# Attention phase re-pipelined: batched q/k norm roots through Sqrt, SBUF copy of q/k, longer stage lags, and PE warm-up matmuls

A Trainium2 kernel in raw Bass, reviewed for correctness before it was run.

## The reference

~~~python
import numpy as np
import jax
import jax.numpy as jnp
def _softmax(x, axis=-1):
    return jax.nn.softmax(x, axis=axis)
def _gelu(x):
    return jax.nn.gelu(x, approximate=True)
def _silu(x):
    return jax.nn.silu(x)
def _sigmoid(x):
    return jax.nn.sigmoid(x)
def _layernorm(x, axis=-1, eps=1e-05):
    m = jnp.mean(x, axis=axis, keepdims=True)
    v = jnp.var(x, axis=axis, keepdims=True)
    return (x - m) / jnp.sqrt(v + eps)
def _scatter_add(tgt, idx, src, axis=0):
    return tgt.at[idx].add(src)
def _segment_sum(src, seg, n):
    return jax.ops.segment_sum(src, seg, n)
kernel_name = 'mk_cond_resid_d2_seqx_r8_415984'
def setup_inputs(seed: int=0):
    np.random.seed(seed)
    _w = jnp.asarray
    def _rec_inputs():
        import jax
        import jax.numpy as jnp
        _rk = jax.random.key(seed)
        x = -1.394e-06 + 0.9999 * jax.random.normal(jax.random.fold_in(_rk, 1), (32, 32, 256), jnp.float32)
        _lenS = 32 - jax.random.randint(jax.random.fold_in(_rk, 7), (32,), 0, max(1, 32 // 4) + 1, jnp.int32)
        _lenS2 = 32 - jax.random.randint(jax.random.fold_in(_rk, 8), (32,), 0, max(1, 32 // 4) + 1, jnp.int32)
        cond_2048 = -0.00499425 + 1.0058 * jax.random.normal(jax.random.fold_in(_rk, 11), (32, 256), jnp.float32)
        return (x, cond_2048)
    x, cond_2048 = _rec_inputs()
    def _L0_cond_setup():
        import jax, jax.numpy as jnp
        import numpy as np
        B, T, D = (16, 128, 256)
        key = jax.random.key(seed)
        k0, k1, k2, k3 = jax.random.split(key, 4)
        scale = 1.0 / np.sqrt(D)
        return {'initial_state': jax.random.normal(k0, (B, D), jnp.float32), 'inputs': jax.random.normal(k1, (B, T, D), jnp.float32), 'W_ih': jax.random.normal(k2, (D, 3 * D), jnp.float32) * scale, 'W_hh': jax.random.normal(k3, (D, 3 * D), jnp.float32) * scale, 'b_ih': jnp.zeros((3 * D,), jnp.float32), 'b_hh': jnp.zeros((3 * D,), jnp.float32)}
    _L0_cond_all = _L0_cond_setup()
    _L0_cond_in = {k: v for k, v in _L0_cond_all.items() if k in ('W_ih', 'W_hh', 'b_ih', 'b_hh')}
    del _L0_cond_all
    def _L1_cond_setup():
        import jax, jax.numpy as jnp
        import numpy as np
        HEADS = 16
        EPS = 1e-06
        def _rms_norm(x, g):
            xf = x.astype(jnp.float32)
            y = xf * jax.lax.rsqrt(jnp.mean(xf * xf, axis=-1, keepdims=True) + EPS)
            return y.astype(x.dtype) * g
        key = jax.random.key(seed)
        ks = jax.random.split(key, 6)
        b, n, dim, emb_dim = (4, 256, 256, 256)
        d_head = dim // HEADS
        return {'x': jax.random.normal(ks[0], (b, n, dim), jnp.float32), 'emb': jax.random.normal(ks[1], (b, 1, emb_dim), jnp.float32), 'W_emb': jax.random.normal(ks[2], (emb_dim, 2 * dim), jnp.float32) * emb_dim ** (-0.5), 'b_emb': jnp.zeros((2 * dim,), jnp.float32), 'g_norm': jnp.ones((dim,), jnp.float32), 'W_qkv': jax.random.normal(ks[3], (dim, 3 * dim), jnp.float32) * dim ** (-0.5), 'g_q': jnp.ones((d_head,), jnp.float32), 'g_k': jnp.ones((d_head,), jnp.float32), 'W_out': jax.random.normal(ks[4], (dim, dim), jnp.float32) * dim ** (-0.5)}
    _L1_cond_all = _L1_cond_setup()
    _L1_cond_in = {k: v for k, v in _L1_cond_all.items() if k in ('W_emb', 'b_emb', 'g_norm', 'W_qkv', 'g_q', 'g_k', 'W_out')}
    del _L1_cond_all
    return {'x': x, 'cond_2048': cond_2048, 'L0_cond_W_ih': _L0_cond_in['W_ih'], 'L0_cond_W_hh': _L0_cond_in['W_hh'], 'L0_cond_b_ih': _L0_cond_in['b_ih'], 'L0_cond_b_hh': _L0_cond_in['b_hh'], 'L1_cond_W_emb': _L1_cond_in['W_emb'], 'L1_cond_b_emb': _L1_cond_in['b_emb'], 'L1_cond_g_norm': _L1_cond_in['g_norm'], 'L1_cond_W_qkv': _L1_cond_in['W_qkv'], 'L1_cond_g_q': _L1_cond_in['g_q'], 'L1_cond_g_k': _L1_cond_in['g_k'], 'L1_cond_W_out': _L1_cond_in['W_out']}
def reference(x, cond_2048, L0_cond_W_ih, L0_cond_W_hh, L0_cond_b_ih, L0_cond_b_hh, L1_cond_W_emb, L1_cond_b_emb, L1_cond_g_norm, L1_cond_W_qkv, L1_cond_g_q, L1_cond_g_k, L1_cond_W_out):
    import jax
    import jax.numpy as jnp
    def _L0_cond_ref(initial_state, inputs, W_ih, W_hh, b_ih, b_hh):
        import jax, jax.numpy as jnp
        import numpy as np
        B, T, D = (16, 128, 256)
        def cell(h, x):
            gi = x @ W_ih + b_ih
            gh = h @ W_hh + b_hh
            i_r, i_z, i_n = jnp.split(gi, 3, axis=-1)
            h_r, h_z, h_n = jnp.split(gh, 3, axis=-1)
            r = jax.nn.sigmoid(i_r + h_r)
            z = jax.nn.sigmoid(i_z + h_z)
            n = jnp.tanh(i_n + r * h_n)
            h_new = (1.0 - z) * n + z * h
            return (h_new, h_new)
        xs = jnp.swapaxes(inputs, 0, 1)
        _, hs = jax.lax.scan(cell, initial_state, xs)
        return jnp.swapaxes(hs, 0, 1)
    def _L1_cond_ref(x, emb, W_emb, b_emb, g_norm, W_qkv, g_q, g_k, W_out):
        import jax, jax.numpy as jnp
        import numpy as np
        HEADS = 16
        EPS = 1e-06
        def _rms_norm(x, g):
            xf = x.astype(jnp.float32)
            y = xf * jax.lax.rsqrt(jnp.mean(xf * xf, axis=-1, keepdims=True) + EPS)
            return y.astype(x.dtype) * g
        b, n, dim = x.shape
        h = HEADS
        d = dim // h
        scale_shift = emb @ W_emb + b_emb
        scale, shift = jnp.split(scale_shift, 2, axis=-1)
        xn = _rms_norm(x, g_norm) * (1.0 + scale) + shift
        qkv = xn @ W_qkv
        qkv = qkv.reshape(b, n, 3, h, d)
        q, k, v = jnp.moveaxis(qkv, 2, 0)
        q = jnp.swapaxes(q, 1, 2)
        k = jnp.swapaxes(k, 1, 2)
        v = jnp.swapaxes(v, 1, 2)
        q = _rms_norm(q, g_q)
        k = _rms_norm(k, g_k)
        logits = jnp.einsum('bhqd,bhkd->bhqk', q, k) * d ** (-0.5)
        attn = jax.nn.softmax(logits, axis=-1)
        o = jnp.einsum('bhqk,bhkd->bhqd', attn, v)
        o = jnp.swapaxes(o, 1, 2).reshape(b, n, dim)
        return o + o @ W_out
    x = x + _L0_cond_ref(cond_2048, x, L0_cond_W_ih, L0_cond_W_hh, L0_cond_b_ih, L0_cond_b_hh)
    x = x + _L1_cond_ref(x, cond_2048[:, None, :], L1_cond_W_emb, L1_cond_b_emb, L1_cond_g_norm, L1_cond_W_qkv, L1_cond_g_q, L1_cond_g_k, L1_cond_W_out)
    return x
_drawn_inputs = setup_inputs
def setup_inputs(seed=0):
    import zlib
    import numpy as np
    out = dict(_drawn_inputs(seed))
    spreads = {'L0_cond_b_ih': (0.0, 0.1),
     'L0_cond_b_hh': (0.0, 0.1),
     'L1_cond_b_emb': (0.0, 0.1),
     'L1_cond_g_norm': (1.0, 0.2),
     'L1_cond_g_q': (1.0, 0.2),
     'L1_cond_g_k': (1.0, 0.582)}
    factors = {}
    for name, (base, spread) in spreads.items():
        noise = np.random.default_rng([zlib.crc32(name.encode()), seed]).standard_normal(out[name].shape)
        drawn = base * np.exp(spread * noise) if base else spread * noise
        out[name] = jnp.asarray(drawn.astype(out[name].dtype))
    for name, factor in factors.items():
        out[name] = (out[name] * factor).astype(out[name].dtype)
    return out
~~~

## The kernel before

This version passed the check below.

~~~python
from contextlib import ExitStack
import concourse.bass as bass
from concourse import mybir
F32 = mybir.dt.float32
BF16 = mybir.dt.bfloat16
ALU = mybir.AluOpType
ACT = mybir.ActivationFunctionType
AX = mybir.AxisListType
P = 128
B, T, D = 32, 32, 256
J = 4
C = D // J
A = D // P
G = 4
HEADS, DH = 16, 16
NT = B * T // P
BT = P // T
HC = P // DH
VW = BT * DH + BT
EPS = 1e-6
def build(nc, x, cond, w_ih, w_hh, b_ih, b_hh, w_emb, b_emb, g_norm, w_qkv, g_q, g_k, w_out, out, x1_dram):
    with ExitStack() as ctx:
        def sb(name, shape, dt=F32):
            return ctx.enter_context(nc.sbuf_tensor(name, shape, dt))
        def sem(name):
            return ctx.enter_context(nc.semaphore(name))
        X = sb("X", [P, T, C])
        Wih = sb("Wih", [P, A, 3 * D])
        Whh = sb("Whh", [P, A, 3 * D])
        Wemb = sb("Wemb", [P, A, 2 * D])
        Wqkv = sb("Wqkv", [P, A, 3 * D])
        Wout = sb("Wout", [P, A, D])
        bih = sb("bih", [1, 3 * D])
        bhh = sb("bhh", [1, 3 * D])
        bemb_jb = sb("bemb_jb", [P, 2, C])
        gnorm_jb = sb("gnorm_jb", [P, C])
        gq_p = sb("gq_p", [P, 1])
        gk_p = sb("gk_p", [P, 1])
        ident = sb("ident", [P, P])
        same_b = sb("same_b", [P, P])
        head_mask = sb("head_mask", [P, HC])
        ones3 = sb("ones3", [P, 32], BF16)
        bias3 = sb("bias3", [P, 4, D], BF16)
        bsum = sb("bsum", [1, 4, D])
        bhi = sb("bhi", [1, 4, D], BF16)
        blo = sb("blo", [1, 4, D])
        bmid = sb("bmid", [1, 4, D], BF16)
        eps_col = sb("eps_col", [P, 1])
        H = sb("H", [P, T + 1, C])
        hT = sb("hT", [P, 2, A, 32])
        xT = sb("xT", [P, 2, A, 32])
        r_sb = sb("r_sb", [P, C])
        z_sb = sb("z_sb", [P, C])
        n_sb = sb("n_sb", [P, C])
        rh = sb("rh", [P, C])
        npre = sb("npre", [P, C])
        zc = sb("zc", [P, C])
        zh = sb("zh", [P, C])
        u_sb = sb("u_sb", [P, C])
        X1 = sb("X1", [P, T, C])
        sq_junk = sb("sq_junk", [P, 2, C])
        ssq = sb("ssq", [P, T])
        ms = sb("ms", [P, T])
        half = sb("half", [P, T])
        rms = sb("rms", [P, T])
        gain = sb("gain", [P, C])
        shift = sb("shift", [P, C])
        y0 = sb("y0", [P, C])
        y = sb("y", [P, C])
        yT = sb("yT", [P, A, B, T])
        x1tok = sb("x1tok", [P, NT, D])
        sq = sb("sq", [P, 2 * D])
        qkss = sb("qkss", [P, 2 * HEADS])
        qkln = sb("qkln", [P, 2 * HEADS])
        qkr = sb("qkr", [P, 2 * HEADS])
        qkn = sb("qkn", [P, 2, 2 * D])
        qT = sb("qT", [P, 2, A, P])
        kT = sb("kT", [P, A, P])
        kblk = sb("kblk", [P, 2, A, HC, P])
        vblk = sb("vblk", [P, 3, HEADS, VW])
        mx = sb("mx", [P, HEADS])
        sm = sb("sm", [P, HEADS, T])
        ex = sb("ex", [P, HEADS * T])
        pT = sb("pT", [P, 2, HEADS * T])
        rden = sb("rden", [P, 4, BT])
        on = sb("on", [P, BT, 2, 2, DH])
        oT = sb("oT", [P, 2, A, BT, T])
        fin = sb("fin", [P, 2, D])
        banks = [ctx.enter_context(nc.psum_tensor(f"bank{i}", [P, 512], F32)) for i in range(8)]
        psA = [banks[0][:, 0:3 * C], banks[1][:, 0:3 * C]]
        psZ = [banks[2][:, 0:C], banks[3][:, 0:C]]
        psE = banks[7][:, 0:2 * C]
        psR = banks[6][:, 0:T]
        psQK = [banks[4], banks[5]]
        psV = banks[6]
        psT = banks[7]
        psS = [banks[0], banks[1]]
        psO = banks[2]
        psY = banks[3]
        d_cond, d_whh, d_wih, d_bias = sem("d_cond"), sem("d_whh"), sem("d_wih"), sem("d_bias")
        d_x = [sem(f"d_x{i}") for i in range(3)]
        d_emb, d_qkv, d_out_w, d_gqk = sem("d_emb"), sem("d_qkv"), sem("d_out_w"), sem("d_gqk")
        d_x1st, d_x1ld = sem("d_x1st"), sem("d_x1ld")
        d_res = [sem("d_res0"), sem("d_res1")]
        c_same, c_ident, c_mask, c_ones3, c_bias = (sem(s) for s in ("c_same", "c_ident", "c_mask", "c_ones3", "c_bias"))
        c_gk, c_wout, c_v = sem("c_gk"), sem("c_wout"), sem("c_v")
        p_A, p_Z = sem("p_A"), sem("p_Z")
        a_r, a_z, a_n = sem("a_r"), sem("a_z"), sem("a_n")
        v_rh, v_npre, v_zc, v_zh, v_u, v_h, v_hT, v_xT = (sem(s) for s in (
            "v_rh", "v_npre", "v_zc", "v_zh", "v_u", "v_h", "v_hT", "v_xT"))
        v_x1, a_ss, p_ss, v_ms, g_half, g_rms, v_y0, v_y, v_yT = (sem(s) for s in (
            "v_x1", "a_ss", "p_ss", "v_ms", "g_half", "g_rms", "v_y0", "v_y", "v_yT"))
        p_E, v_gs = sem("p_E"), sem("v_gs")
        p_qk, p_v, p_t, p_s, p_o, p_y = (sem(s) for s in ("p_qk", "p_v", "p_t", "p_s", "p_o", "p_y"))
        a_sq, a_ln, a_rr, a_q, a_k, a_kb, a_v, a_e = (sem(s) for s in (
            "a_sq", "a_ln", "a_rr", "a_q", "a_k", "a_kb", "a_v", "a_e"))
        v_ss, v_qkn, v_kb, v_mx, v_sm, v_pT, v_rd, v_on, v_oT, v_fin = (sem(s) for s in (
            "v_ss", "v_qkn", "v_kb", "v_mx", "v_sm", "v_pT", "v_rd", "v_on", "v_oT", "v_fin"))
        x_jb = x.rearrange("b t (j c) -> j b t c", j=J)
        x1_jb = x1_dram.rearrange("b t (j c) -> j b t c", j=J)
        cond_jb = cond.rearrange("b (j c) -> j b c", j=J)
        x1_tok = x1_dram.rearrange("(n b) t d -> (b t) n d", n=NT)
        out_tok = out.rearrange("(n b) t d -> n (b t) d", n=NT)
        def rows_T(w):
            return w.rearrange("(j a i) n -> a j i n", a=A, i=32)
        XCUT = [0, 4, 12, T]
        block = ctx.enter_context(nc.Block())
        @block.sync
        def _(sp):
            for j in range(J):
                sp.dma_start(H[32 * j:32 * j + 32, 0, :], cond_jb[j]).then_inc(d_cond, 16)
            for a in range(A):
                sp.dma_start(Whh[:, a, :], rows_T(w_hh)[a]).then_inc(d_whh, 16)
            for a in range(A):
                sp.dma_start(Wemb[:, a, :], rows_T(w_emb)[a]).then_inc(d_emb, 16)
            for j in range(J):
                jb = slice(32 * j, 32 * j + 32)
                sp.dma_start(gnorm_jb[jb, :], g_norm.rearrange("(j o c) -> j o c", j=J, o=1)[j].broadcast_to([32, C])).then_inc(d_emb, 16)
                sp.dma_start(bemb_jb[jb, :, :],
                             b_emb.rearrange("(s j o c) -> j o s c", j=J, s=2, o=1)[j].broadcast_to([32, 2, C])).then_inc(d_emb, 16)
            for a in range(A):
                sp.dma_start(Wqkv[:, a, :], rows_T(w_qkv)[a]).then_inc(d_qkv, 16)
                sp.dma_start(Wout[:, a, :], w_out[P * a:P * a + P, :]).then_inc(d_out_w, 16)
            for h in range(HC):
                sp.dma_start(gq_p[DH * h:DH * h + DH, :], g_q.rearrange("(d o) -> d o", o=1)).then_inc(d_gqk, 16)
                sp.dma_start(gk_p[DH * h:DH * h + DH, :], g_k.rearrange("(d o) -> d o", o=1)).then_inc(d_gqk, 16)
            for q in range(T // 8):
                sp.wait_ge(v_x1, 8 * q + 8)
                for j in range(J):
                    sp.dma_start(x1_jb[j][:, 8 * q:8 * q + 8, :], X1[32 * j:32 * j + 32, 8 * q:8 * q + 8, :]).then_inc(d_x1st, 16)
            sp.wait_ge(d_x1st, 16 * J * (T // 8))
            sp.dma_start(x1tok[:, :, :], x1_tok).then_inc(d_x1ld, 16)
            for n in range(NT):
                sp.wait_ge(v_fin, n + 1)
                sp.dma_start(out_tok[n], fin[:, n % 2, :]).then_inc(d_res[n % 2], 16)
            for k in range(2):
                sp.wait_ge(d_res[k], 16 * (NT // 2))
        @block.gpsimd
        def _(pool):
            pool.memset(ones3[:, :], 0.0).then_inc(c_ones3, 1)
            pool.wait_ge(c_ones3, 1)
            for r in range(3):
                pool.memset(ones3[32 * r:32 * r + 1, :], 1.0).then_inc(c_ones3, 1)
                pool.wait_ge(c_ones3, 2 + r)
            pool.memset(half[:, :], -0.5).then_inc(g_half, 1)
            pool.memset(eps_col[:, :], EPS).then_inc(g_half, 1)
            pool.wait_ge(g_half, 2)
            pool.memset(same_b[:, :], 0.0).then_inc(c_same, 1)
            for k in range(J):
                pool.wait_ge(c_same, 1 + k)
                v = same_b[:, :].rearrange("p (j b) -> p j b", j=J)
                pool.affine_select(out=v, in_=v, compare_op=ALU.not_equal, fill=1.0, base=-32 * k,
                                   pattern=[[0, J], [-1, 32]], channel_multiplier=1).then_inc(c_same, 1)
            pool.wait_ge(c_same, 1 + J)
            pool.memset(ident[:, :], 0.0).then_inc(c_ident, 1)
            pool.wait_ge(c_ident, 1)
            pool.affine_select(out=ident[:, :], in_=ident[:, :], compare_op=ALU.not_equal, fill=1.0, base=0,
                               pattern=[[-1, P]], channel_multiplier=1).then_inc(c_ident, 1)
            pool.wait_ge(c_ident, 2)
            pool.memset(head_mask[:, :], 1.0).then_inc(c_mask, 1)
            pool.wait_ge(c_mask, 1)
            pool.affine_select(out=head_mask[:, :], in_=head_mask[:, :], compare_op=ALU.is_ge, fill=0.0, base=0,
                               pattern=[[-DH, HC]], channel_multiplier=1).then_inc(c_mask, 1)
            pool.wait_ge(c_mask, 2)
            pool.affine_select(out=head_mask[:, :], in_=head_mask[:, :], compare_op=ALU.is_ge, fill=0.0, base=DH - 1,
                               pattern=[[DH, HC]], channel_multiplier=-1).then_inc(c_mask, 1)
            pool.wait_ge(c_mask, 3)
            for k in range(3):
                pool.memset(vblk[:, k, :, :], 0.0).then_inc(c_v, 1)
                pool.wait_ge(c_v, k + 1)
            for b in range(BT):
                for k in range(3):
                    pool.memset(vblk[32 * b:32 * b + 32, k, :, BT * DH + b:BT * DH + b + 1], 1.0).then_inc(c_v, 1)
            pool.wait_ge(c_v, 3 + 3 * BT)
            for q in range(T // G):
                pool.wait_ge(v_ms, q + 1)
                pool.tensor_tensor(rms[:, G * q:G * q + G], ms[:, G * q:G * q + G], half[:, G * q:G * q + G],
                                   ALU.pow).then_inc(g_rms, 1)
        @block.scalar
        def _(act):
            act.dma_start(bih[:, :], b_ih.rearrange("(o n) -> o n", o=1)).then_inc(d_bias, 16)
            act.dma_start(bhh[:, :], b_hh.rearrange("(o n) -> o n", o=1)).then_inc(d_bias, 16)
            for part in range(3):
                for j in range(J):
                    s = slice(XCUT[part], XCUT[part + 1])
                    act.dma_start(X[32 * j:32 * j + 32, s, :], x_jb[j][:, s, :]).then_inc(d_x[part], 16)
                if part == 0:
                    for a in range(A):
                        act.dma_start(Wih[:, a, :], rows_T(w_ih)[a]).then_inc(d_wih, 16)
            def sum_squares(t):
                act.wait_ge(v_x1, t + 1)
                if t >= 2:
                    act.wait_ge(a_ss, t - 1)
                act.activation(sq_junk[:, t % 2, :], X1[:, t, :], ACT.Square, accum_out=ssq[:, t:t + 1]).then_inc(a_ss, 1)
            for t in range(T):
                act.wait_ge(p_A, t + 1)
                if t >= 1:
                    act.wait_ge(v_rh, t)
                act.activation(r_sb[:, :], psA[t % 2][:, 0:C], ACT.Sigmoid).then_inc(a_r, 1)
                act.wait_ge(p_Z, t + 1)
                if t >= 1:
                    act.wait_ge(v_zh, t)
                act.activation(z_sb[:, :], psZ[t % 2], ACT.Sigmoid).then_inc(a_z, 1)
                act.wait_ge(v_npre, t + 1)
                if t >= 1:
                    act.wait_ge(v_u, t)
                act.activation(n_sb[:, :], npre[:, :], ACT.Tanh).then_inc(a_n, 1)
                if t >= 1:
                    sum_squares(t - 1)
            sum_squares(T - 1)
            def squares(n):
                act.wait_ge(p_qk, n + 1)
                if n >= 1:
                    act.wait_ge(v_ss, n)
                act.activation(sq[:, :], psQK[n % 2][:, :], ACT.Square).then_inc(a_sq, 1)
            def rsqrt(n):
                act.wait_ge(g_half, 2)
                act.wait_ge(v_ss, n + 1)
                act.activation(qkln[:, :], qkss[:, :], ACT.Ln, scale=1.0 / DH, bias=eps_col[:, :]).then_inc(a_ln, 1)
                act.wait_ge(a_ln, n + 1)
                if n >= 1:
                    act.wait_ge(v_qkn, n)
                act.activation(qkr[:, :], qkln[:, :], ACT.Exp, scale=-0.5).then_inc(a_rr, 1)
            def v_operand(n):
                act.wait_ge(p_v, n + 1)
                act.wait_ge(c_v, 3 + 3 * BT)
                if n >= 3:
                    act.wait_ge(p_o, n - 2)
                for b in range(BT):
                    rows = slice(32 * b, 32 * b + 32)
                    act.activation(vblk[rows, n % 3, :, DH * b:DH * b + DH],
                                   psV[rows, 0:D].rearrange("p (h d) -> p h d", d=DH), ACT.Copy).then_inc(a_v, 1)
            def qk_T(n):
                act.wait_ge(p_t, n + 1)
                act.wait_ge(c_gk, 2)
                if n >= 2:
                    act.wait_ge(p_s, n - 1)
                if n >= 1:
                    act.wait_ge(v_kb, n)
                act.activation(kT[:, :, :], psT[:, 2 * P:4 * P].rearrange("p (a t) -> p a t", a=A), ACT.Copy).then_inc(a_k, 1)
                act.activation(qT[:, n % 2, :, :], psT[:, 0:2 * P].rearrange("p (a t) -> p a t", a=A), ACT.Copy,
                               scale=gq_p[:, 0:1]).then_inc(a_q, 1)
                act.wait_ge(a_k, n + 1)
                for h in range(HC // 2):
                    act.activation(kblk[:, n % 2, :, h, :], kT[:, :, :], ACT.Copy,
                                   scale=head_mask[:, h:h + 1]).then_inc(a_kb, 1)
            def exps(n):
                act.wait_ge(v_sm, n + 1)
                if n >= 1:
                    act.wait_ge(v_pT, n)
                act.activation(ex[:, :], sm[:, :, :].rearrange("p h k -> p (h k)"), ACT.Exp).then_inc(a_e, 1)
            for n in range(NT + 2):
                if n < NT:
                    squares(n)
                if n >= 2:
                    exps(n - 2)
                if n < NT:
                    rsqrt(n)
                    v_operand(n)
                if 1 <= n <= NT:
                    qk_T(n - 1)
        @block.vector
        def _(dve):
            dve.wait_ge(d_bias, 32)
            dve.tensor_tensor(bsum[:, 0, :], bih[:, 0:D], bhh[:, 0:D], ALU.add).then_inc(c_bias, 1)
            dve.tensor_tensor(bsum[:, 3, :], bih[:, D:2 * D], bhh[:, D:2 * D], ALU.add).then_inc(c_bias, 1)
            dve.tensor_copy(bsum[:, 1, :], bhh[:, 2 * D:3 * D]).then_inc(c_bias, 1)
            dve.tensor_copy(bsum[:, 2, :], bih[:, 2 * D:3 * D]).then_inc(c_bias, 1)
            dve.wait_ge(c_bias, 4)
            dve.tensor_copy(bhi[:, :, :], bsum[:, :, :]).then_inc(c_bias, 1)
            dve.wait_ge(c_bias, 5)
            dve.tensor_tensor(blo[:, :, :], bsum[:, :, :], bhi[:, :, :], ALU.subtract).then_inc(c_bias, 1)
            dve.wait_ge(c_bias, 6)
            dve.tensor_copy(bmid[:, :, :], blo[:, :, :]).then_inc(c_bias, 1)
            dve.memset(bias3[:, :, :], 0.0).then_inc(c_bias, 1)
            dve.wait_ge(c_bias, 8)
            dve.tensor_copy(bias3[0:1, :, :], bhi[:, :, :]).then_inc(c_bias, 1)
            dve.tensor_copy(bias3[32:33, :, :], bmid[:, :, :]).then_inc(c_bias, 1)
            dve.tensor_tensor(bias3[64:65, :, :], blo[:, :, :], bmid[:, :, :], ALU.subtract).then_inc(c_bias, 1)
            def part_of(t):
                return 0 if t < XCUT[1] else 1 if t < XCUT[2] else 2
            def x_transpose(t):
                dve.wait_ge(d_x[part_of(t)], 16 * J)
                if t >= 2:
                    dve.wait_ge(p_Z, t - 1)
                dve.transpose(xT[:, t % 2, :, :].rearrange("p a b -> p (a b)"), X[:, t, :]).then_inc(v_xT, 1)
            dve.wait_ge(d_cond, 16 * J)
            dve.transpose(hT[:, 0, :, :].rearrange("p a b -> p (a b)"), H[:, 0, :]).then_inc(v_hT, 1)
            x_transpose(0)
            x_transpose(1)
            dve.wait_ge(d_emb, 16 * (A + 2 * J))
            dve.wait_ge(p_E, 1)
            dve.scalar_tensor_tensor(out=gain[:, :], in0=psE[:, 0:C], scalar=1.0, in1=bemb_jb[:, 0, :],
                                     op0=ALU.add, op1=ALU.add).then_inc(v_gs, 1)
            dve.tensor_tensor(shift[:, :], psE[:, C:2 * C], bemb_jb[:, 1, :], ALU.add).then_inc(v_gs, 1)
            dve.wait_ge(v_gs, 1)
            dve.tensor_tensor(gain[:, :], gain[:, :], gnorm_jb[:, :], ALU.mult).then_inc(v_gs, 1)
            def residual(t):
                dve.wait_ge(v_h, t + 1)
                dve.tensor_tensor(X1[:, t, :], X[:, t, :], H[:, t + 1, :], ALU.add).then_inc(v_x1, 1)
            def mean_square(q):
                dve.wait_ge(p_ss, q + 1)
                dve.tensor_scalar(ms[:, G * q:G * q + G], psR[:, G * q:G * q + G], 1.0 / D, EPS,
                                  ALU.mult, ALU.add).then_inc(v_ms, 1)
            def norm(t):
                dve.wait_ge(g_rms, t // G + 1)
                dve.wait_ge(v_x1, t + 1)
                dve.wait_ge(v_gs, 3)
                dve.scalar_tensor_tensor(out=y0[:, :], in0=X1[:, t, :], scalar=rms[:, t:t + 1], in1=gain[:, :],
                                         op0=ALU.mult, op1=ALU.mult).then_inc(v_y0, 1)
                dve.wait_ge(v_y0, t + 1)
                dve.tensor_tensor(y[:, :], y0[:, :], shift[:, :], ALU.add).then_inc(v_y, 1)
                dve.wait_ge(v_y, t + 1)
                dve.transpose(yT[:, :, :, t], y[:, :]).then_inc(v_yT, 1)
            LAG = G + 2
            for t in range(T):
                h_new = H[:, t + 1, :]
                dve.wait_ge(a_r, t + 1)
                dve.tensor_tensor(rh[:, :], psA[t % 2][:, C:2 * C], r_sb[:, :], ALU.mult).then_inc(v_rh, 1)
                dve.wait_ge(v_rh, t + 1)
                dve.tensor_tensor(npre[:, :], psA[t % 2][:, 2 * C:3 * C], rh[:, :], ALU.add).then_inc(v_npre, 1)
                dve.wait_ge(a_z, t + 1)
                dve.tensor_scalar(zc[:, :], z_sb[:, :], -1.0, 1.0, ALU.mult, ALU.add).then_inc(v_zc, 1)
                dve.tensor_tensor(zh[:, :], z_sb[:, :], H[:, t, :], ALU.mult).then_inc(v_zh, 1)
                dve.wait_ge(v_zc, t + 1)
                dve.wait_ge(a_n, t + 1)
                dve.tensor_tensor(u_sb[:, :], zc[:, :], n_sb[:, :], ALU.mult).then_inc(v_u, 1)
                dve.wait_ge(v_u, t + 1)
                dve.tensor_tensor(h_new, u_sb[:, :], zh[:, :], ALU.add).then_inc(v_h, 1)
                dve.wait_ge(v_h, t + 1)
                if t < T - 1:
                    dve.transpose(hT[:, (t + 1) % 2, :, :].rearrange("p a b -> p (a b)"), h_new).then_inc(v_hT, 1)
                residual(t)
                if t + 2 < T:
                    x_transpose(t + 2)
                if t % G == 1 and t > G:
                    mean_square(t // G - 1)
                if t >= LAG + 1:
                    norm(t - LAG - 1)
            mean_square(T // G - 1)
            for t in range(T - LAG - 1, T):
                norm(t)
            dve.wait_ge(d_gqk, 16 * 2 * HC)
            dve.wait_ge(c_mask, 3)
            dve.wait_ge(c_ident, 2)
            dve.tensor_scalar(gq_p[:, :], gq_p[:, :], DH ** -0.5, None, ALU.mult).then_inc(c_gk, 1)
            dve.tensor_scalar(head_mask[:, :], head_mask[:, :], gk_p[:, 0:1], None, ALU.mult).then_inc(c_gk, 1)
            dve.wait_ge(d_out_w, 16 * A)
            for a in range(A):
                dve.tensor_tensor(Wout[:, a, P * a:P * a + P], Wout[:, a, P * a:P * a + P], ident[:, :],
                                  ALU.add).then_inc(c_wout, 1)
            def qk_norm(n):
                dve.wait_ge(a_sq, n + 1)
                if n >= 1:
                    dve.wait_ge(a_ln, n)
                dve.tensor_reduce(qkss[:, :], sq[:, :].rearrange("p (h d) -> p h d", d=DH), AX.X, ALU.add).then_inc(v_ss, 1)
            def qk_scale(n):
                dve.wait_ge(a_rr, n + 1)
                if n >= 2:
                    dve.wait_ge(p_t, n - 1)
                dve.tensor_tensor(qkn[:, n % 2, :].rearrange("p (h d) -> p h d", d=DH),
                                  psQK[n % 2][:, :].rearrange("p (h d) -> p h d", d=DH),
                                  qkr[:, :].unsqueeze(2).broadcast_to([P, 2 * HEADS, DH]), ALU.mult).then_inc(v_qkn, 1)
            def k_blocks(n):
                dve.wait_ge(a_k, n + 1)
                dve.wait_ge(c_gk, 2)
                if n >= 2:
                    dve.wait_ge(p_s, n - 1)
                for h in range(HC // 2, HC):
                    last = dve.tensor_scalar(kblk[:, n % 2, :, h, :], kT[:, :, :], head_mask[:, h:h + 1], None, ALU.mult)
                last.then_inc(v_kb, 1)
            def softmax_shift(n):
                S = psS[n % 2][:, :].rearrange("p (h k) -> p h k", k=T)
                dve.wait_ge(p_s, n + 1)
                dve.tensor_reduce(mx[:, :], S, AX.X, ALU.max).then_inc(v_mx, 1)
                dve.wait_ge(v_mx, n + 1)
                if n >= 1:
                    dve.wait_ge(a_e, n)
                dve.tensor_tensor(sm[:, :, :], S, mx[:, :].unsqueeze(2).broadcast_to([P, HEADS, T]),
                                  ALU.subtract).then_inc(v_sm, 1)
            def p_transpose(n):
                dve.wait_ge(a_e, n + 1)
                if n >= 2:
                    dve.wait_ge(p_o, n - 1)
                dve.transpose(pT[:, n % 2, :], ex[:, :]).then_inc(v_pT, 1)
            def o_norm(n):
                O = psO[:, 0:4 * VW].rearrange("p (c w) -> p c w", w=VW)
                dve.wait_ge(p_o, n + 1)
                dve.reciprocal(rden[:, :, :], O[:, :, BT * DH:VW]).then_inc(v_rd, 1)
                dve.wait_ge(v_rd, n + 1)
                for s in range(4):
                    last = dve.tensor_tensor(on[:, :, s // 2, s % 2, :],
                                             O[:, s, 0:BT * DH].rearrange("p (b d) -> p b d", d=DH),
                                             rden[:, s, :].unsqueeze(2).broadcast_to([P, BT, DH]), ALU.mult)
                last.then_inc(v_on, 1)
                dve.wait_ge(v_on, n + 1)
                if n >= 2:
                    dve.wait_ge(p_y, n - 1)
                for a in range(A):
                    last = dve.transpose(oT[:, n % 2, a, :, :],
                                         on[:, :, a, :, :].rearrange("p b s d -> p b (s d)"))
                last.then_inc(v_oT, 1)
            def last_residual(n):
                dve.wait_ge(p_y, n + 1)
                dve.wait_ge(d_x1ld, 16)
                if n >= 2:
                    dve.wait_ge(d_res[n % 2], 16 * (n // 2))
                dve.tensor_tensor(fin[:, n % 2, :], psY[:, 0:D], x1tok[:, n, :], ALU.add).then_inc(v_fin, 1)
            for n in range(NT + 4):
                if n < NT:
                    qk_norm(n)
                if 2 <= n < NT + 2:
                    softmax_shift(n - 2)
                if n < NT:
                    qk_scale(n)
                if 1 <= n <= NT:
                    k_blocks(n - 1)
                if 2 <= n < NT + 2:
                    p_transpose(n - 2)
                if 3 <= n < NT + 3:
                    o_norm(n - 3)
                if n >= 4:
                    last_residual(n - 4)
        @block.tensor
        def _(pe):
            def gate(out_ps, cols, stationary, w, sl, start, stop):
                for j in range(J):
                    rows = slice(32 * j, 32 * j + 32)
                    last = pe.matmul(out_ps[rows, cols], stationary, w[:, sl[0], sl[1], C * j:C * j + C],
                                     start=start, stop=stop, skip_group_check=True)
                return last
            wih = Wih[:, :, :].rearrange("p a (g n) -> p a g n", g=3)
            whh = Whh[:, :, :].rearrange("p a (g n) -> p a g n", g=3)
            wemb = Wemb[:, :, :].rearrange("p a (g n) -> p a g n", g=2)
            def x_gates(t):
                pa, pz = psA[t % 2], psZ[t % 2]
                for j in range(J):
                    rows = slice(32 * j, 32 * j + 32)
                    pe.matmul(pa[rows, :].rearrange("p (g c) -> p g c", g=3), ones3[:, :], bias3[:, 0:3, C * j:C * j + C],
                              start=True, stop=False, skip_group_check=True)
                for j in range(J):
                    rows = slice(32 * j, 32 * j + 32)
                    pe.matmul(pz[rows, :], ones3[:, :], bias3[:, 3, C * j:C * j + C],
                              start=True, stop=False, skip_group_check=True)
                pe.wait_ge(v_xT, t + 1)
                for a in range(A):
                    for j in range(J):
                        rows = slice(32 * j, 32 * j + 32)
                        pe.matmul(pa[rows, :].rearrange("p (g c) -> p g c", g=3)[:, 0::2, :], xT[:, t % 2, a, :],
                                  wih[:, a, 0::2, C * j:C * j + C], start=False, stop=False, skip_group_check=True)
                for a in range(A):
                    for j in range(J):
                        rows = slice(32 * j, 32 * j + 32)
                        pe.matmul(pz[rows, :], xT[:, t % 2, a, :], wih[:, a, 1, C * j:C * j + C],
                                  start=False, stop=False, skip_group_check=True)
            def h_gates(t):
                pa, pz = psA[t % 2], psZ[t % 2]
                pe.wait_ge(v_hT, t + 1)
                for a in range(A):
                    for j in range(J):
                        rows = slice(32 * j, 32 * j + 32)
                        last = pe.matmul(pa[rows, 0:2 * C].rearrange("p (g c) -> p g c", g=2), hT[:, t % 2, a, :],
                                         whh[:, a, 0::2, C * j:C * j + C], start=False, stop=(a == A - 1),
                                         skip_group_check=True)
                last.then_inc(p_A, 1)
                for a in range(A):
                    for j in range(J):
                        rows = slice(32 * j, 32 * j + 32)
                        last = pe.matmul(pz[rows, :], hT[:, t % 2, a, :], whh[:, a, 1, C * j:C * j + C],
                                         start=False, stop=(a == A - 1), skip_group_check=True)
                last.then_inc(p_Z, 1)
            pe.wait_ge(c_ones3, 4)
            pe.wait_ge(c_bias, 11)
            pe.wait_ge(d_wih, 16 * A)
            x_gates(0)
            pe.wait_ge(d_whh, 16 * A)
            for t in range(T):
                h_gates(t)
                if t == 0:
                    pe.wait_ge(d_emb, 16 * (A + 2 * J))
                    for a in range(A):
                        for j in range(J):
                            rows = slice(32 * j, 32 * j + 32)
                            last = pe.matmul(psE[rows, :].rearrange("p (g c) -> p g c", g=2), hT[:, 0, a, :],
                                             wemb[:, a, :, C * j:C * j + C], start=(a == 0), stop=(a == A - 1),
                                             skip_group_check=True)
                    last.then_inc(p_E, 1)
                if t + 1 < T:
                    if t >= 1:
                        pe.wait_ge(a_z, t)
                        pe.wait_ge(v_npre, t)
                    x_gates(t + 1)
                if t % G == 0 and t > 0:
                    q = t // G - 1
                    if q == 0:
                        pe.wait_ge(c_same, 1 + J)
                    pe.wait_ge(a_ss, G * q + G)
                    if q >= 1:
                        pe.wait_ge(v_ms, q)
                    pe.matmul(psR[:, G * q:G * q + G], same_b[:, :], ssq[:, G * q:G * q + G],
                              start=True, stop=True, skip_group_check=True).then_inc(p_ss, 1)
            q = T // G - 1
            pe.wait_ge(a_ss, T)
            pe.wait_ge(v_ms, q)
            pe.matmul(psR[:, G * q:G * q + G], same_b[:, :], ssq[:, G * q:G * q + G],
                      start=True, stop=True, skip_group_check=True).then_inc(p_ss, 1)
            def project(n):
                if n == 0:
                    pe.wait_ge(d_qkv, 16 * A)
                    pe.wait_ge(v_yT, T)
                if n >= 2:
                    pe.wait_ge(v_qkn, n - 1)
                for a in range(A):
                    toks = yT[:, a, BT * n:BT * n + BT, :].rearrange("p b t -> p (b t)")
                    last = pe.matmul(psQK[n % 2][:, :], toks, Wqkv[:, a, 0:2 * D], start=(a == 0), stop=(a == A - 1))
                last.then_inc(p_qk, 1)
                if n >= 1:
                    pe.wait_ge(a_v, BT * n)
                for a in range(A):
                    toks = yT[:, a, BT * n:BT * n + BT, :].rearrange("p b t -> p (b t)")
                    last = pe.matmul(psV[:, 0:D], toks, Wqkv[:, a, 2 * D:3 * D], start=(a == 0), stop=(a == A - 1))
                last.then_inc(p_v, 1)
            def transposes(n):
                pe.wait_ge(v_qkn, n + 1)
                if n >= 1:
                    pe.wait_ge(a_q, n)
                for c in range(4):
                    last = pe.transpose(psT[:, P * c:P * c + P], qkn[:, n % 2, P * c:P * c + P], ident[:, :])
                last.then_inc(p_t, 1)
            def scores(n):
                pe.wait_ge(a_q, n + 1)
                pe.wait_ge(a_kb, (HC // 2) * (n + 1))
                pe.wait_ge(v_kb, n + 1)
                if n >= 2:
                    pe.wait_ge(v_sm, n - 1)
                for a in range(A):
                    for b in range(BT):
                        cols = slice(32 * b, 32 * b + 32)
                        last = pe.matmul(psS[n % 2][cols, D * a:D * a + D].rearrange("p (h k) -> p h k", k=T),
                                         qT[:, n % 2, a, cols], kblk[:, n % 2, a, :, cols], start=True, stop=True)
                last.then_inc(p_s, 1)
            def attend(n):
                pe.wait_ge(v_pT, n + 1)
                pe.wait_ge(a_v, BT * (n + 1))
                if n >= 1:
                    pe.wait_ge(v_on, n)
                for cs in range(4):
                    for g in range(4):
                        h = 8 * (cs // 2) + 2 * g + cs % 2
                        last = pe.matmul(psO[32 * g:32 * g + 32, VW * cs:VW * cs + VW], pT[:, n % 2, T * h:T * h + T],
                                         vblk[:, n % 3, h, :], start=True, stop=True)
                last.then_inc(p_o, 1)
            def out_project(n):
                pe.wait_ge(v_oT, n + 1)
                pe.wait_ge(c_wout, A)
                if n >= 1:
                    pe.wait_ge(v_fin, n)
                for a in range(A):
                    last = pe.matmul(psY[:, 0:D], oT[:, n % 2, a, :, :].rearrange("p b t -> p (b t)"), Wout[:, a, :],
                                     start=(a == 0), stop=(a == A - 1))
                last.then_inc(p_y, 1)
            pe.wait_ge(c_ident, 2)
            for n in range(NT + 4):
                if n < NT:
                    project(n)
                if 2 <= n < NT + 2:
                    scores(n - 2)
                if 3 <= n < NT + 3:
                    attend(n - 3)
                if n >= 4:
                    out_project(n - 4)
                if n < NT:
                    transposes(n)
_INS = ["x", "cond_2048", "L0_cond_W_ih", "L0_cond_W_hh", "L0_cond_b_ih", "L0_cond_b_hh", "L1_cond_W_emb",
        "L1_cond_b_emb", "L1_cond_g_norm", "L1_cond_W_qkv", "L1_cond_g_q", "L1_cond_g_k", "L1_cond_W_out"]
def kernel(**inputs):
    import numpy as _np
    import concourse.bacc as _bacc
    from concourse import mybir as _mybir
    from concourse.bass_utils import run_bass_kernel_spmd as _run
    nc = _bacc.Bacc("TRN2", target_bir_lowering=False, num_devices=1)
    arrays, args = {}, []
    for name in _INS:
        a = _np.ascontiguousarray(inputs[name])
        arrays[f"in_{name}_dram"] = a
        args.append(nc.dram_tensor(f"in_{name}_dram", a.shape, _mybir.dt.from_np(a.dtype), kind="ExternalInput").ap())
    args.append(nc.dram_tensor("out_0_dram", (B, T, D), F32, kind="ExternalOutput").ap())
    args.append(nc.dram_tensor("x1_scratch", (B, T, D), F32, kind="Internal").ap())
    build(nc, *args)
    r = _run(nc, [arrays], core_ids=[0])
    return r.results[0]["out_0_dram"]
~~~

## The change

The change keeps the Exp and root activations apart, so that ScalarE does not swap activation tables on every tile. The q/k projections of all eight tiles are copied to SBUF, the mean squares are inverted on VectorE in batches of four, and each batch takes one Sqrt. Stages after that run with lags of 4, 5, 8 and 9 tiles, with the v projection moved next to the scores and the shifted logits held in three slots. A few matmuls on zeros warm the tensor engine clock while the first loads arrive.

~~~diff
--- before.py
+++ after.py
@@ -15,10 +15,15 @@
 HEADS, DH = 16, 16
 NT = B * T // P
 BT = P // T
 HC = P // DH
+NB = 4
+LAG_T, LAG_S, LAG_PV, LAG_Y = NB, NB + 1, NT, NT + 1
 VW = BT * DH + BT
 EPS = 1e-6
+WARM = 7
+def batch(k):
+    return slice(NB * k, NB * k + NB)
 def build(nc, x, cond, w_ih, w_hh, b_ih, b_hh, w_emb, b_emb, g_norm, w_qkv, g_q, g_k, w_out, out, x1_dram):
     with ExitStack() as ctx:
         def sb(name, shape, dt=F32):
             return ctx.enter_context(nc.sbuf_tensor(name, shape, dt))
@@ -44,9 +49,9 @@
         bsum = sb("bsum", [1, 4, D])
         bhi = sb("bhi", [1, 4, D], BF16)
         blo = sb("blo", [1, 4, D])
         bmid = sb("bmid", [1, 4, D], BF16)
-        eps_col = sb("eps_col", [P, 1])
+        warm = sb("warm", [P, 512])
         H = sb("H", [P, T + 1, C])
         hT = sb("hT", [P, 2, A, 32])
         xT = sb("xT", [P, 2, A, 32])
         r_sb = sb("r_sb", [P, C])
@@ -69,18 +74,20 @@
         y = sb("y", [P, C])
         yT = sb("yT", [P, A, B, T])
         x1tok = sb("x1tok", [P, NT, D])
         sq = sb("sq", [P, 2 * D])
-        qkss = sb("qkss", [P, 2 * HEADS])
-        qkln = sb("qkln", [P, 2 * HEADS])
-        qkr = sb("qkr", [P, 2 * HEADS])
+        qk = sb("qk", [P, NT, 2 * D])
+        qkss = sb("qkss", [P, NT, 2 * HEADS])
+        qkms = sb("qkms", [P, NT, 2 * HEADS])
+        qkinv = sb("qkinv", [P, NT, 2 * HEADS])
+        qkr = sb("qkr", [P, NT, 2 * HEADS])
         qkn = sb("qkn", [P, 2, 2 * D])
         qT = sb("qT", [P, 2, A, P])
         kT = sb("kT", [P, A, P])
         kblk = sb("kblk", [P, 2, A, HC, P])
         vblk = sb("vblk", [P, 3, HEADS, VW])
         mx = sb("mx", [P, HEADS])
-        sm = sb("sm", [P, HEADS, T])
+        sm = sb("sm", [P, 3, HEADS, T])
         ex = sb("ex", [P, HEADS * T])
         pT = sb("pT", [P, 2, HEADS * T])
         rden = sb("rden", [P, 4, BT])
         on = sb("on", [P, BT, 2, 2, DH])
@@ -101,8 +108,9 @@
         d_x = [sem(f"d_x{i}") for i in range(3)]
         d_emb, d_qkv, d_out_w, d_gqk = sem("d_emb"), sem("d_qkv"), sem("d_out_w"), sem("d_gqk")
         d_x1st, d_x1ld = sem("d_x1st"), sem("d_x1ld")
         d_res = [sem("d_res0"), sem("d_res1")]
+        c_warm = sem("c_warm")
         c_same, c_ident, c_mask, c_ones3, c_bias = (sem(s) for s in ("c_same", "c_ident", "c_mask", "c_ones3", "c_bias"))
         c_gk, c_wout, c_v = sem("c_gk"), sem("c_wout"), sem("c_v")
         p_A, p_Z = sem("p_A"), sem("p_Z")
         a_r, a_z, a_n = sem("a_r"), sem("a_z"), sem("a_n")
@@ -111,12 +119,12 @@
         v_x1, a_ss, p_ss, v_ms, g_half, g_rms, v_y0, v_y, v_yT = (sem(s) for s in (
             "v_x1", "a_ss", "p_ss", "v_ms", "g_half", "g_rms", "v_y0", "v_y", "v_yT"))
         p_E, v_gs = sem("p_E"), sem("v_gs")
         p_qk, p_v, p_t, p_s, p_o, p_y = (sem(s) for s in ("p_qk", "p_v", "p_t", "p_s", "p_o", "p_y"))
-        a_sq, a_ln, a_rr, a_q, a_k, a_kb, a_v, a_e = (sem(s) for s in (
-            "a_sq", "a_ln", "a_rr", "a_q", "a_k", "a_kb", "a_v", "a_e"))
-        v_ss, v_qkn, v_kb, v_mx, v_sm, v_pT, v_rd, v_on, v_oT, v_fin = (sem(s) for s in (
-            "v_ss", "v_qkn", "v_kb", "v_mx", "v_sm", "v_pT", "v_rd", "v_on", "v_oT", "v_fin"))
+        a_sq, a_qk, a_rr, a_q, a_k, a_kb, a_v, a_e = (sem(s) for s in (
+            "a_sq", "a_qk", "a_rr", "a_q", "a_k", "a_kb", "a_v", "a_e"))
+        v_ms2, v_inv, v_ss, v_qkn, v_kb, v_mx, v_sm, v_pT, v_rd, v_on, v_oT, v_fin = (sem(s) for s in (
+            "v_ms2", "v_inv", "v_ss", "v_qkn", "v_kb", "v_mx", "v_sm", "v_pT", "v_rd", "v_on", "v_oT", "v_fin"))
         x_jb = x.rearrange("b t (j c) -> j b t c", j=J)
         x1_jb = x1_dram.rearrange("b t (j c) -> j b t c", j=J)
         cond_jb = cond.rearrange("b (j c) -> j b c", j=J)
         x1_tok = x1_dram.rearrange("(n b) t d -> (b t) n d", n=NT)
@@ -162,10 +170,9 @@
             for r in range(3):
                 pool.memset(ones3[32 * r:32 * r + 1, :], 1.0).then_inc(c_ones3, 1)
                 pool.wait_ge(c_ones3, 2 + r)
             pool.memset(half[:, :], -0.5).then_inc(g_half, 1)
-            pool.memset(eps_col[:, :], EPS).then_inc(g_half, 1)
-            pool.wait_ge(g_half, 2)
+            pool.wait_ge(g_half, 1)
             pool.memset(same_b[:, :], 0.0).then_inc(c_same, 1)
             for k in range(J):
                 pool.wait_ge(c_same, 1 + k)
                 v = same_b[:, :].rearrange("p (j b) -> p j b", j=J)
@@ -232,16 +239,12 @@
                 act.wait_ge(p_qk, n + 1)
                 if n >= 1:
                     act.wait_ge(v_ss, n)
                 act.activation(sq[:, :], psQK[n % 2][:, :], ACT.Square).then_inc(a_sq, 1)
-            def rsqrt(n):
-                act.wait_ge(g_half, 2)
-                act.wait_ge(v_ss, n + 1)
-                act.activation(qkln[:, :], qkss[:, :], ACT.Ln, scale=1.0 / DH, bias=eps_col[:, :]).then_inc(a_ln, 1)
-                act.wait_ge(a_ln, n + 1)
-                if n >= 1:
-                    act.wait_ge(v_qkn, n)
-                act.activation(qkr[:, :], qkln[:, :], ACT.Exp, scale=-0.5).then_inc(a_rr, 1)
+                act.activation(qk[:, n, :], psQK[n % 2][:, :], ACT.Copy).then_inc(a_qk, 1)
+            def roots(k):
+                act.wait_ge(v_inv, k + 1)
+                act.activation(qkr[:, batch(k), :], qkinv[:, batch(k), :], ACT.Sqrt).then_inc(a_rr, 1)
             def v_operand(n):
                 act.wait_ge(p_v, n + 1)
                 act.wait_ge(c_v, 3 + 3 * BT)
                 if n >= 3:
@@ -267,21 +270,23 @@
             def exps(n):
                 act.wait_ge(v_sm, n + 1)
                 if n >= 1:
                     act.wait_ge(v_pT, n)
-                act.activation(ex[:, :], sm[:, :, :].rearrange("p h k -> p (h k)"), ACT.Exp).then_inc(a_e, 1)
-            for n in range(NT + 2):
-                if n < NT:
-                    squares(n)
-                if n >= 2:
-                    exps(n - 2)
-                if n < NT:
-                    rsqrt(n)
-                    v_operand(n)
-                if 1 <= n <= NT:
-                    qk_T(n - 1)
+                act.activation(ex[:, :], sm[:, n % 3, :, :].rearrange("p h k -> p (h k)"), ACT.Exp).then_inc(a_e, 1)
+            for i in range(NT + LAG_PV + 1):
+                if i < NT:
+                    squares(i)
+                if i % NB == NB - 1 and i < NT:
+                    roots(i // NB)
+                if 0 <= i - LAG_PV < NT:
+                    exps(i - LAG_PV)
+                if 0 <= i - LAG_T < NT:
+                    qk_T(i - LAG_T)
+                if 0 <= i - LAG_S < NT:
+                    v_operand(i - LAG_S)
         @block.vector
         def _(dve):
+            dve.memset(warm[:, :], 0.0).then_inc(c_warm, 1)
             dve.wait_ge(d_bias, 32)
             dve.tensor_tensor(bsum[:, 0, :], bih[:, 0:D], bhh[:, 0:D], ALU.add).then_inc(c_bias, 1)
             dve.tensor_tensor(bsum[:, 3, :], bih[:, D:2 * D], bhh[:, D:2 * D], ALU.add).then_inc(c_bias, 1)
             dve.tensor_copy(bsum[:, 1, :], bhh[:, 2 * D:3 * D]).then_inc(c_bias, 1)
@@ -368,20 +373,24 @@
             dve.wait_ge(d_out_w, 16 * A)
             for a in range(A):
                 dve.tensor_tensor(Wout[:, a, P * a:P * a + P], Wout[:, a, P * a:P * a + P], ident[:, :],
                                   ALU.add).then_inc(c_wout, 1)
-            def qk_norm(n):
+            def qk_sums(n):
                 dve.wait_ge(a_sq, n + 1)
-                if n >= 1:
-                    dve.wait_ge(a_ln, n)
-                dve.tensor_reduce(qkss[:, :], sq[:, :].rearrange("p (h d) -> p h d", d=DH), AX.X, ALU.add).then_inc(v_ss, 1)
+                dve.tensor_reduce(qkss[:, n, :], sq[:, :].rearrange("p (h d) -> p h d", d=DH), AX.X, ALU.add).then_inc(v_ss, 1)
+            def inverses(k):
+                dve.wait_ge(v_ss, NB * k + NB)
+                dve.tensor_scalar(qkms[:, batch(k), :], qkss[:, batch(k), :], 1.0 / DH, EPS, ALU.mult, ALU.add).then_inc(v_ms2, 1)
+                dve.wait_ge(v_ms2, k + 1)
+                dve.reciprocal(qkinv[:, batch(k), :], qkms[:, batch(k), :]).then_inc(v_inv, 1)
             def qk_scale(n):
-                dve.wait_ge(a_rr, n + 1)
+                dve.wait_ge(a_rr, n // NB + 1)
+                dve.wait_ge(a_qk, n + 1)
                 if n >= 2:
                     dve.wait_ge(p_t, n - 1)
                 dve.tensor_tensor(qkn[:, n % 2, :].rearrange("p (h d) -> p h d", d=DH),
-                                  psQK[n % 2][:, :].rearrange("p (h d) -> p h d", d=DH),
-                                  qkr[:, :].unsqueeze(2).broadcast_to([P, 2 * HEADS, DH]), ALU.mult).then_inc(v_qkn, 1)
+                                  qk[:, n, :].rearrange("p (h d) -> p h d", d=DH),
+                                  qkr[:, n, :].unsqueeze(2).broadcast_to([P, 2 * HEADS, DH]), ALU.mult).then_inc(v_qkn, 1)
             def k_blocks(n):
                 dve.wait_ge(a_k, n + 1)
                 dve.wait_ge(c_gk, 2)
                 if n >= 2:
@@ -393,11 +402,11 @@
                 S = psS[n % 2][:, :].rearrange("p (h k) -> p h k", k=T)
                 dve.wait_ge(p_s, n + 1)
                 dve.tensor_reduce(mx[:, :], S, AX.X, ALU.max).then_inc(v_mx, 1)
                 dve.wait_ge(v_mx, n + 1)
-                if n >= 1:
-                    dve.wait_ge(a_e, n)
-                dve.tensor_tensor(sm[:, :, :], S, mx[:, :].unsqueeze(2).broadcast_to([P, HEADS, T]),
+                if n >= 3:
+                    dve.wait_ge(a_e, n - 2)
+                dve.tensor_tensor(sm[:, n % 3, :, :], S, mx[:, :].unsqueeze(2).broadcast_to([P, HEADS, T]),
                                   ALU.subtract).then_inc(v_sm, 1)
             def p_transpose(n):
                 dve.wait_ge(a_e, n + 1)
                 if n >= 2:
@@ -425,23 +434,25 @@
                 dve.wait_ge(d_x1ld, 16)
                 if n >= 2:
                     dve.wait_ge(d_res[n % 2], 16 * (n // 2))
                 dve.tensor_tensor(fin[:, n % 2, :], psY[:, 0:D], x1tok[:, n, :], ALU.add).then_inc(v_fin, 1)
-            for n in range(NT + 4):
-                if n < NT:
-                    qk_norm(n)
-                if 2 <= n < NT + 2:
-                    softmax_shift(n - 2)
-                if n < NT:
-                    qk_scale(n)
-                if 1 <= n <= NT:
-                    k_blocks(n - 1)
-                if 2 <= n < NT + 2:
-                    p_transpose(n - 2)
-                if 3 <= n < NT + 3:
-                    o_norm(n - 3)
-                if n >= 4:
-                    last_residual(n - 4)
+            for i in range(NT + LAG_Y + 1):
+                if i < NT:
+                    qk_sums(i)
+                if i % NB == NB - 1 and i < NT:
+                    inverses(i // NB)
+                if 0 <= i - LAG_S < NT:
+                    softmax_shift(i - LAG_S)
+                if 0 <= i - LAG_T + 1 < NT:
+                    qk_scale(i - LAG_T + 1)
+                if 0 <= i - LAG_T < NT:
+                    k_blocks(i - LAG_T)
+                if 0 <= i - LAG_PV < NT:
+                    p_transpose(i - LAG_PV)
+                if 0 <= i - LAG_PV - 1 < NT:
+                    o_norm(i - LAG_PV - 1)
+                if 0 <= i - LAG_Y < NT:
+                    last_residual(i - LAG_Y)
         @block.tensor
         def _(pe):
             def gate(out_ps, cols, stationary, w, sl, start, stop):
                 for j in range(J):
@@ -488,8 +499,11 @@
                         rows = slice(32 * j, 32 * j + 32)
                         last = pe.matmul(pz[rows, :], hT[:, t % 2, a, :], whh[:, a, 1, C * j:C * j + C],
                                          start=False, stop=(a == A - 1), skip_group_check=True)
                 last.then_inc(p_Z, 1)
+            pe.wait_ge(c_warm, 1)
+            for k in range(WARM):
+                pe.matmul(psY[:, :], warm[:, 0:P], warm[:, :], start=True, stop=True, skip_group_check=True)
             pe.wait_ge(c_ones3, 4)
             pe.wait_ge(c_bias, 11)
             pe.wait_ge(d_wih, 16 * A)
             x_gates(0)
@@ -528,13 +542,14 @@
                 if n == 0:
                     pe.wait_ge(d_qkv, 16 * A)
                     pe.wait_ge(v_yT, T)
                 if n >= 2:
-                    pe.wait_ge(v_qkn, n - 1)
+                    pe.wait_ge(a_qk, n - 1)
                 for a in range(A):
                     toks = yT[:, a, BT * n:BT * n + BT, :].rearrange("p b t -> p (b t)")
                     last = pe.matmul(psQK[n % 2][:, :], toks, Wqkv[:, a, 0:2 * D], start=(a == 0), stop=(a == A - 1))
                 last.then_inc(p_qk, 1)
+            def project_v(n):
                 if n >= 1:
                     pe.wait_ge(a_v, BT * n)
                 for a in range(A):
                     toks = yT[:, a, BT * n:BT * n + BT, :].rearrange("p b t -> p (b t)")
@@ -579,19 +594,20 @@
                     last = pe.matmul(psY[:, 0:D], oT[:, n % 2, a, :, :].rearrange("p b t -> p (b t)"), Wout[:, a, :],
                                      start=(a == 0), stop=(a == A - 1))
                 last.then_inc(p_y, 1)
             pe.wait_ge(c_ident, 2)
-            for n in range(NT + 4):
-                if n < NT:
-                    project(n)
-                if 2 <= n < NT + 2:
-                    scores(n - 2)
-                if 3 <= n < NT + 3:
-                    attend(n - 3)
-                if n >= 4:
-                    out_project(n - 4)
-                if n < NT:
-                    transposes(n)
+            for i in range(NT + LAG_Y + 1):
+                if i < NT:
+                    project(i)
+                if 0 <= i - LAG_S < NT:
+                    scores(i - LAG_S)
+                    project_v(i - LAG_S)
+                if 0 <= i - LAG_T < NT:
+                    transposes(i - LAG_T)
+                if 0 <= i - LAG_PV < NT:
+                    attend(i - LAG_PV)
+                if 0 <= i - LAG_Y < NT:
+                    out_project(i - LAG_Y)
 _INS = ["x", "cond_2048", "L0_cond_W_ih", "L0_cond_W_hh", "L0_cond_b_ih", "L0_cond_b_hh", "L1_cond_W_emb",
         "L1_cond_b_emb", "L1_cond_g_norm", "L1_cond_W_qkv", "L1_cond_g_q", "L1_cond_g_k", "L1_cond_W_out"]
 def kernel(**inputs):
     import numpy as _np
~~~

## The check

The check is the build for the chip, then a run in the instruction-level simulator with its race detector on. The run must end, and the outputs must be finite and agree with the reference within bounds. The ways it can end:

A. it passes
B. a data race: two accesses to the same memory (SBUF, PSUM or DRAM) that nothing orders, a PSUM bank conflict among them
C. a semaphore race: a wait that different increments can meet, or an increment or clear that is not ordered with a wait and can change what the wait sees
D. deadlock or hang: instructions wait on each other for ever, whether the build finds the cycle, the simulator stops, or the run times out
E. NaN or inf turns up in an output or on the way
F. wrong values: finite, but they differ from the reference by more than the check allows
G. a read of memory that was never written or still holds another tile's data, or an access out of bounds
H. the build refuses the kernel: no space, an operand or instruction that the hardware rules do not allow, or a check of the builder such as low-precision accumulation
I. the chip stops the program with an error

## The review, before the run

Constants: NT = 8, BT = 4, NB = 4; LAG_T, LAG_S, LAG_PV, LAG_Y = 4, 5, 8, 9. Trip numbers below are `i`.

**Deadlock (largest risk, since all three loops were reordered).**
- Trip 3: DVE runs `qk_sums(3)` and `inverses(0)` (v_ss 4), ACT runs `roots(0)`, then DVE runs `qk_scale(0)` (a_rr 1). `squares(3)` needs only v_ss 3. No cycle. Trip 7 repeats this with v_ss 8, v_inv 2 and a_rr 2.
- Trip 5: `scores(0)` needs a_q 1, a_kb 4 and v_kb 1, all from trip 4. `transposes(1)` needs v_qkn 2 from trip 4.
- Trip 8 is the tightest.
  - `softmax_shift(3)` waits a_e 1, from `exps(0)`, which is first on ACT that trip.
  - `k_blocks(4)` waits a_k 5, from `qk_T(4)`, which waits p_t 5. PE issues `transposes(4)` before `attend(0)`.
  - `attend(0)` then gets v_pT 1, and `v_operand(3)` gets p_o 1 last on ACT.
- Trip 9: `attend(1)` needs v_pT 2 and v_on 1. DVE gives both before it blocks in `last_residual(0)` on p_y 1, and `out_project(0)` follows `attend(1)`. Later trips shift by one.
- `project_v(n)` waits a_v 4n, from `v_operand(n-1)` one trip earlier, whose p_o n-3 also comes that trip.
- Ends: `exps(7)` is at 15; `o_norm(7)`, `out_project(7)` and `last_residual(7)` are at 16. All lie inside the ranges of 17 and 18.

**Buffers and banks.**
- psQK: ACT reads it twice (Square, then Copy). `project(n)` waits `a_qk, n - 1`, which the later read raises; ACT completes in order. The old `transposes` relied on this too, waiting only on a_q. DVE no longer reads these banks.
- `sq`: `squares(n)` waits v_ss n. Safe.
- `qk`, `qkss`, `qkms`, `qkinv`, `qkr` have one slot per tile and are written once. Readers wait a_qk n+1, v_ss 4k+4, v_ms2 k+1, v_inv k+1 and a_rr n//4+1.
- `sm`: three slots. `softmax_shift(n)` waits `a_e, n - 2`, meaning `exps(n-3)` is done. Correct.
- `mx`: one slot. p_s n+1 implies v_kb n+1, and `k_blocks(n)` follows `softmax_shift(n-1)` on DVE, so the old read is done.
- `kT`: `qk_T(n)` waits p_t n+1, and `transposes(n)` now follows `scores(n-1)`, which waited a_kb 4n. ACT's own reads are covered, and DVE's by v_kb n.
- `vblk`: three slots; `v_operand(n)` waits p_o n-2, so `attend(n-3)` is done.
- psV: a_v 4n before rewrite. psT: a_q n. psS: v_sm n-1. psO: v_on n. psY: v_fin n.
- `qkn`, `qT`, `kblk`, `pT`, `oT` and `fin` keep their two slots and old waits, which still name the right tile.
- Bank 6 (psR, then psV) and banks 0–3 change role only after `v_yT, T`.

**Warm-up.** The matmuls write bank 3 from zeros, ordered by c_warm 1. `x_gates(1)` is later on the same engine and opens each quadrant of `psZ[1]` with `start=True`, so neither data nor written-bits survive in `psZ[1]`. The Trainium skill's PSUM page supports that clearing rule. N = 512 fp32 fills exactly one bank.

**Semaphores.** Every new one has one incrementing engine. `g_half` now reaches 1 and the only remaining wait is 1. `a_ln` and `eps_col` have no users left. About 74 are in use.

**Space and operands.** SBUF comes to about 172 KB per partition, below the roughly 208 KiB usable. `batch(k)` slices give matching [128, 4, 32] shapes. Sqrt uses default bias and scale, so no constant column is needed.

**Numerics.** sqrt(1/(ss/16 + 1e-6)) equals the reference rsqrt, and its argument is always positive. The skill's ScalarE page steers rsqrt to exactly this reciprocal-then-Sqrt form.

**Least trusted place:** trip 8, where the three-slot `sm` and `vblk` rings close across three engines, together with the single a_qk release of psQK. Both work out.

A 92%, B 3%, C 0.5%, D 2%, E 0.5%, F 1%, G 0.3%, H 0.5%, I 0.2%.
Forecast: A.

## The result

The version passed the check.

## Why

The version passed, so the orderings below held in the simulated run. The broken variants named here are traced by hand and were not run. The only other evidence is that the version before the change also passed.

**Stage order at trip 8.** With lags 4, 5, 8 and 9, trip 8 is the first in which every stage from `transposes` to `attend` overlaps.
- On PE, `transposes(4)` stands before `attend(0)`.
- On ACT, `exps(0)` stands before `qk_T(4)`, and `v_operand(3)` is last.
- On DVE, `softmax_shift(3)` stands before `k_blocks(4)`, which stands before `p_transpose(0)`.

The chain closes forward. `exps(0)` raises a_e to 1, so `softmax_shift(3)` proceeds. `transposes(4)` feeds `qk_T(4)`, which feeds `k_blocks(4)`. DVE then reaches `p_transpose(0)`, `attend(0)` gets v_pT 1, and `v_operand(3)` gets p_o 1.

Two leftovers of the old order would each have made a cycle.
- On PE, if `attend(0)` stood before `transposes(4)`, it would wait on `p_transpose(0)`. That stands behind `k_blocks(4)`, which waits for `qk_T(4)`, which waits for `transposes(4)`.
- On ACT, if `v_operand(3)` stood before `qk_T(4)`, it would wait on `attend(0)`. That waits, through `p_transpose(0)` and `k_blocks(4)`, for `qk_T(4)`.

**Three slots of `sm`.** Tile n is written in trip n+5 and read in trip n+8. The guard is `dve.wait_ge(a_e, n - 2)`, which means `exps(n-3)`, the last reader of slot `n % 3`, is done. A wait one lower would let DVE overwrite logits still being read. Two slots with a wait of n-1 would stop in trip 8. There `softmax_shift(3)` stands before `p_transpose(0)` on DVE and would wait for `exps(1)`, which itself waits for v_pT 1 from `p_transpose(0)`.

**psQK released by the copy.** ACT reads the bank twice, and `act.activation(qk[:, n, :], psQK[n % 2][:, :], ACT.Copy).then_inc(a_qk, 1)` comes second. `project(n)` waits `a_qk, n - 1`, so the copy of tile n-2 is done, and ACT's in-order completion covers the Square before it. Waiting on a_sq at that same count would leave the copy unordered with the next projection into its bank in `project(2)` to `project(4)`, where no earlier PE wait covers it. DVE now reads SBUF, so `qk_scale` no longer holds the bank.

**Batches of four.** `inverses(k)` waits `v_ss, NB * k + NB`, and `qk_scale(n)` waits `a_rr, n // NB + 1` and `a_qk, n + 1`. `roots(0)` and `roots(1)` fall in trips 3 and 7. `qk_scale(0)` is in trip 3 and `qk_scale(4)` in trip 7, each behind its `inverses` on DVE. `qk`, `qkss`, `qkms`, `qkinv` and `qkr` have one slot per tile and are written once.

**PSUM banks that change role.** The warm-up writes bank 3. `x_gates(1)` later opens `psZ[1]` there, quadrant by quadrant, with `start=True` on the same engine. All recurrence banks pass to the attention phase behind `pe.wait_ge(v_yT, T)`.

**Numerics.** sqrt(1/(ss/16 + 1e-6)) is the reference's rsqrt of the mean square plus epsilon, with a positive argument. The outputs came within bounds.

**Not settled.** A pass does not say how much error margin was left. It gives no time, so nothing shows whether the batching, longer lags or seven warm-up matmuls make the kernel faster.

## On a chip

Sqrt accuracy on the chip is open: the Trainium skill's "ScalarE: Activation LUTs" page gives a loose 65536 ULP generation budget, though it measured at most 58 ULP over [1,2). The release of psQK rests on ACT completing Square before Copy, as the code is written, and whether the warm-up reaches the fast clock is a timing matter; no chip run is shown for either.

## The review in hindsight

The forecast was right. The deciding step was the trip-by-trip trace of all three loops, above all trip 8. There the review noted that "PE issues `transposes(4)` before `attend(0)`" and that `v_operand(3)` gets its p_o last on ACT. Those two placements differ from the old order, and they keep the new lags free of a cycle. The count for `sm`, where `a_e, n - 2` stands for `exps(n-3)`, was also exact.

There is one small gap. The line on banks changing role names bank 6 and banks 0–3 but leaves out bank 7, which goes from psE to psT. It is safe for the same reason: `transposes(0)` follows `project(0)`, which waits `v_yT, T`, on PE. The review called trip 8 tight without showing which orders would have failed.

## What to carry to other kernels

When pipeline lags change, trace the trips in which stages first overlap, engine by engine, and check that each wait is met by an instruction that is neither queued behind it nor waiting, through other engines, on one that is. An order that was safe under the old lags may form a cycle under the new ones.
For each ring of k slots, check that the writer of tile n waits for the reader of tile n-k, and count the trips between write and read against k.
When the readers of a PSUM bank change, check that its release covers every read: the last one if they sit on one engine that completes in order, each of them if they sit on several.
